# A change to a kernel

A Trainium2 kernel in raw Bass. Each change is traced through the code before it is run; then its result is given, and at the end why.

## The inputs

From the reference program:

~~~python
kernel_name = 'mk_conv_preact_d2_conv_nchw256_r2_3f93f1'
~~~

The reference program's inputs, by name, type and shape:

~~~text
x: float32 [2, 128, 32, 32]
L0_conv_Wq: float32 [8, 16, 16]
L0_conv_bq: float32 [8, 16]
L0_conv_Wk: float32 [8, 16, 16]
L0_conv_bk: float32 [8, 16]
L0_conv_Wv: float32 [8, 16, 16]
L0_conv_bv: float32 [8, 16]
L0_conv_Wp: float32 [8, 16, 16]
L0_conv_bp: float32 [8, 16]
L1_conv_conv_w: float32 [128, 1, 7, 7]
L1_conv_conv_b: float32 [128]
L1_conv_ln_g: float32 [128]
L1_conv_ln_b: float32 [128]
L1_conv_w1: float32 [128, 512]
L1_conv_b1: float32 [512]
L1_conv_w2: float32 [512, 128]
L1_conv_b2: float32 [128]
~~~

## The kernel

This version passes the check below. Parts that the changes do not touch are left out, as marked.

~~~python
from contextlib import ExitStack
import concourse.bass as bass
from concourse import mybir
F32 = mybir.dt.float32
BF16 = mybir.dt.bfloat16
F32R = mybir.dt.float32r
ACT = mybir.ActivationFunctionType
ALU = mybir.AluOpType
AX = mybir.AxisListType
P = 128
B = 2
HEADS, D = 8, 16
SIDE = 32
N = SIDE * SIDE
T = B * HEADS
NT = N // P
HALF = N // 2
PARTS = 2
TERMS = 3
STACK = TERMS * D
ROWS = STACK + PARTS
GROUP_ROWS = 64
CELLS = 3
Q_ORDER = (0, 0, 1)
K_ORDER = (0, 1, 0)
SCALE = float(D) ** -0.5
VW = 32
PR = 4
KS = 7
PAD = KS // 2
WIDE = SIDE + 2 * PAD
PADDED = WIDE * WIDE
SHIFTS = 4
CG = P // SHIFTS
GROUPS = P // CG
SPAN = 2
TAPS = GROUPS * KS * SPAN
HID = 4 * P
FC = HID // P
PE_RUNS = (7, 9)
DVE_TAPS = (12, 17)
PE_TAPS = tuple(n // SPAN * KS + n % SPAN * SHIFTS for n in PE_RUNS)
PE_ROWS = tuple(-(-n // SPAN) for n in PE_RUNS)
POOL_TAPS = KS * KS - PE_TAPS[0] - DVE_TAPS[0]
PIECES = ((0, 0, N), (1, 0, HALF), (1, HALF, N))
OUTPUTS = PIECES[:-1] + ((1, HALF, HALF + N // 4), (1, HALF + N // 4, N))
SPLIT = tuple(max(SIDE // 2, SIDE // 2 + n - 1 - PAD) for n in PE_ROWS)
TOP = tuple(n + PAD for n in SPLIT)
GN_EPS = 1e-5
LN_EPS = 1e-6
(C_GROUP, C_WQ, C_WK) = range(0, 3 * P, P)
(V_BQ, V_BK, V_BP, V_CB, V_G, V_B, V_B2, V_B1) = range(3 * P, 3 * P + 8)
C_SOON = V_B1 + FC
(C_WV, C_WP, C_ID, C_CENTRE, C_MEAN, C_ONES, C_MASK) = range(C_SOON, C_SOON + 7 * P, P)
C_TAPS = C_MASK + CG
C_CONV = C_TAPS + TAPS
C_DEN = C_CONV + KS * KS
C_LAST = C_DEN + P
C_END = C_LAST + P
AHEAD = 2 * NT - 3
LATER = 2
UT_AT = 128
GN_AT = 384
TURN_AT = 4
BANKS = (4, 5, 7)
LAST = (HEADS - 1) * D
FINISH = {(HEADS + 1, 0): ("proj", 0), (HEADS + 1, 2): ("proj", 1), (T - 2, 5): ("mean",), (T - 1, 0): ("var",)}
def uses_of_banks():
    uses = []
    for n in range(T * NT):
        t, j = divmod(n, NT)
        uses += [("half", n, c) for c in range(2)]
        if j == TURN_AT:
            uses.append(("turn", t))
        if (t, j) in FINISH:
            uses.append(FINISH[t, j])
    return uses
def rows_of(t):
    return t // 2 % 2 * GROUP_ROWS
def cell_of(t):
    return (t // 4 * 2 + t % 2) % CELLS * N
def last_in_cell(t):
    return max(s for s in range(t) if rows_of(s) == rows_of(t) and cell_of(s) == cell_of(t))
def build(nc, x, wpack, bvrow, ones3, w1, w2, out):
    pad_dram = nc.dram_tensor("pad_dram", (P, PADDED + SHIFTS), F32, kind="Internal").ap()
    uses = uses_of_banks()
    bank_of = {use: BANKS[n % len(BANKS)] for n, use in enumerate(uses)}
    previous = {use: uses[n - len(BANKS)] for n, use in enumerate(uses) if n >= len(BANKS)}
    with ExitStack() as ctx:
        def sb(name, shape, dt=F32):
            return ctx.enter_context(nc.sbuf_tensor(name, shape, dt))
        def sem(name):
            return ctx.enter_context(nc.semaphore(name))
        xs = sb("xs", [P, B, N])
        xn = sb("xn", [P, B, N])
        w = sb("w", [P, C_END])
        bv = sb("bv", [P, 1])
        bout = sb("bout", [P, 1])
        hl = sb("hl", [P, B, 2, PARTS, N], F32R)
        qs = sb("qs", [P, CELLS * N], F32R)
        ks = sb("ks", [P, CELLS * N], F32R)
        minus = sb("minus", [PARTS, N])
        yc2 = sb("yc2", [P, B, N])
        diag = sb("diag", [P, N])
        va = sb("va", [P, T * NT * VW])
        pr = sb("pr", [P, PR, N])
        mx = sb("mx", [P, 2, NT])
        mparts = sb("mparts", [P, 2, PARTS * NT], F32R)
        mrows = sb("mrows", [PARTS * NT, 2, P], F32R)
        u = sb("u", [P, 2, 2 * P])
        us = sb("us", [P, 2, 2 * P])
        rden = sb("rden", [P, 2, 2 * P])
        on = sb("on", [P, 2, 2 * P])
        rowsums = sb("rowsums", [P, SIDE, KS])
        inside = sb("inside", [P, N])
        nshift = sb("nshift", [P, B])
        oc = sb("oc", [P, B, N])
        x1 = xs
        xpad = sb("xpad", [P, PADDED + SHIFTS])
        xr = sb("xr", [P, GROUPS, PADDED + SHIFTS])
        wt = sb("wt", [P, TAPS, CG])
        gn_tiles = [[sb(f"gn{k}_{n}", [P, m]) for n, m in (("stats", 12), ("chan", 2), ("dev", 1), ("spread", 1),
                                                           ("vareps", 1), ("rstd", 1), ("mean", 1))]
                    for k in range(2 * B)]
        variance = sb("variance", [P, len(PIECES), N // 4])
        vareps = sb("vareps", [P, len(PIECES), NT])
        rstd = sb("rstd", [P, len(PIECES), NT])
        zeros = sb("zeros", [P, NT])
        power = sb("power", [P, NT])
        loaded = sb("loaded", [P, 1])
        warm = sb("warm", [P, HALF], BF16)
        b1s = sb("b1s", [P, FC])
        w1s = sb("w1s", [P, HID])
        w1g = sb("w1g", [P, HID])
        w2s = sb("w2s", [P, FC, P])
        ps = ctx.enter_context(nc.psum_tensor("ps", [P, 8, HALF], F32))
        sm = [ps[:, 2 * i:2 * i + 2, :].rearrange("p a n -> p (a n)") for i in range(2)]
        st = [ps[:, b, :] for b in (4, 5)]
        pv = ps[:, 6, :]
        mi = ps[:, 7, :]
        def bank(*use):
            return ps[:, bank_of[use], :]
        def mt_of(s):
            return (bank("turn", s - 1) if s else mi)[0:PARTS * NT, 0:P]
        def ut_of(t):
            return (bank("turn", t + 1) if t + 1 < T else mi)[:, UT_AT:UT_AT + 2 * P]
        def den_of(t):
            return us[:, t % 2, :] if t < T - 2 else ut_of(t)
        halves = [hl[:, b, :, :, :].rearrange("p i r n -> p (i r n)").bitcast(F32) for b in range(B)]
        spare = halves[1]
        acc = [spare[:, b * N:(b + 1) * N] for b in range(B)]
        acc_pool = halves[0][:, 0:N]
        product = halves[0][:, N:2 * N]
        y = [xn[:, b, :] for b in range(B)]
        yc = [yc2[:, b, :] for b in range(B)]
        sq = y
        yn = yc2
        hid = [halves[0].rearrange("p (f n) -> p f n", f=FC), pr]
        fin = [oc[:, b, :] for b in range(B)]
        lower = ps[:, 4:6, :].rearrange("p a n -> p (a n)")
        upper = ps[:, 6:8, :].rearrange("p a n -> p (a n)")
        projected = [sm, [upper, lower]]
        conv_out = sm[0]
        centred = sm[1]
        mlp_out = lower
        def var_out(k):
            return sm[0][:, 0:quarter(k)] if k == 0 else pv[:, P * k:P * k + quarter(k)]
        def scale_out(k):
            return sm[1] if k == 0 else mi
        def quarter(k):
            return (PIECES[k][2] - PIECES[k][1]) // 4
        def tiles(k):
            return (PIECES[k][2] - PIECES[k][1]) // P
        def var_turned(k):
            return sm[0][:, HALF:HALF + NT] if k == 0 else pv[:, 3 * P + NT * k:3 * P + NT * k + tiles(k)]
        out_v = pv[:, 0:2 * P]
        ident = w[:, C_ID:C_ID + P]
        centre = w[:, C_CENTRE:C_CENTRE + P]
        group = w[:, C_GROUP:C_GROUP + P]
        ones = w[:, C_ONES:C_ONES + P]
        def vec(c, n=1):
            return w[:, c:c + n]
        def image(tile):
            return tile.rearrange("p (a c) -> p a c", c=SIDE)
        def window(k, tap):
            _, lo, hi = PIECES[k]
            dy, dx = tap // KS, tap % KS
            return xpad[:, 0:PADDED].rearrange("p (a c) -> p a c", c=WIDE)[
                :, lo // SIDE + dy:hi // SIDE + dy, dx:dx + SIDE]
        def weight(tap):
            return w[:, C_CONV + tap:C_CONV + tap + 1]
        made = {}
        def S(name, b=None):
            full = name if b is None else f"{name}_{b}"
            if full not in made:
                made[full] = sem(full)
            return made[full]
        s_ready = sem("s_ready")
        max_done = sem("max_done")
        m_step = sem("m_step")
        mt_ready = sem("mt_ready")
        mt_done = sem("mt_done")
        s_mrow = [sem(f"s_mrow{r}") for r in range(2)]
        st_ready = sem("st_ready")
        exp_done = sem("exp_done")
        pv_done = sem("pv_done")
        u_ready = sem("u_ready")
        us_ready = sem("us_ready")
        ot_ready = sem("ot_ready")
        rd_ready = sem("rd_ready")
        ot_done = sem("ot_done")
        block = ctx.enter_context(nc.Block())
        def gn_out(n, k):
            where = bank(("mean", "var")[k]) if n == B else mi
            return where[:, GN_AT + 2 * n + k:GN_AT + 2 * n + k + 1]
        def gn_half(v, n, c, source, *arrived):
            v.wait_ge(*arrived)
            nc.vector.bn_stats(gn_tiles[n][0][:, 6 * c:6 * c + 6],
                               source[:, c * HALF:(c + 1) * HALF]).then_inc(S("gn_stats"), 1)
        def gn_shift(v, n):
            rs, mean = gn_tiles[n][5:7]
            v.wait_ge(S("gn_rstd"), n + 1)
            nc.vector.tensor_scalar(nshift[:, n - B:n - B + 1], mean[:, 0:1], rs[:, 0:1], -1.0, ALU.mult, ALU.mult)\
                .then_inc(S("gn_shift"), 1)
        def gn_aggregate(v, n):
            v.wait_ge(S("gn_stats"), 2 * n + 2)
            nc.vector.bn_aggr(gn_tiles[n][1][:, :], gn_tiles[n][0][:, :]).then_inc(S("gn_chan"), 1)
        def gn_spread(v, n):
            _, chan, dev, spread, _, _, mean = gn_tiles[n]
            v.wait_ge(S("gn_mean"), n + 1)
            v.wait_ge(S("gn_chan"), n + 1)
            nc.vector.tensor_copy(mean[:, :], gn_out(n, 0)).then_inc(S("gn_mean2"), 1)
            v.wait_ge(S("gn_mean2"), n + 1)
            nc.vector.tensor_tensor(dev[:, :], chan[:, 0:1], mean[:, :], ALU.subtract).then_inc(S("gn_dev"), 1)
            v.wait_ge(S("gn_dev"), n + 1)
            nc.vector.scalar_tensor_tensor(out=spread[:, :], in0=dev[:, :], scalar=dev[:, 0:1], in1=chan[:, 1:2],
                                           op0=ALU.mult, op1=ALU.add).then_inc(S("gn_spread"), 1)
        def gn_vareps(v, n):
            v.wait_ge(S("gn_var"), n + 1)
            nc.vector.tensor_scalar(gn_tiles[n][4][:, :], gn_out(n, 1), GN_EPS, None, ALU.add)\
                .then_inc(S("gn_ve"), 1)
        def gn_apply(v, n, source, dest, done):
            rs, mean = gn_tiles[n][5:7]
            v.wait_ge(S("gn_rstd"), n + 1)
            nc.vector.tensor_scalar(dest, source, mean[:, 0:1], rs[:, 0:1],
                                    ALU.subtract, ALU.mult).then_inc(done, 1)
        def gn_pe_mean(t, n):
            t.wait_ge(S("gn_chan"), n + 1)
            nc.tensor.matmul(gn_out(n, 0), group, gn_tiles[n][1][:, 0:1], start=True, stop=True)\
                .then_inc(S("gn_mean"), 1)
        def gn_pe_var(t, n):
            t.wait_ge(S("gn_spread"), n + 1)
            nc.tensor.matmul(gn_out(n, 1), group, gn_tiles[n][3][:, :], start=True, stop=True)\
                .then_inc(S("gn_var"), 1)
        def gn_pool(g, n):
            ve, rs = gn_tiles[n][4:6]
            g.wait_ge(S("gn_ve"), n + 1)
            nc.gpsimd.tensor_tensor(rs[:, :], ve[:, :], power[:, 0:1], ALU.pow).then_inc(S("gn_rstd"), 1)
        def stack(queue, i, t, n):
            order, dst = ((Q_ORDER, qs), (K_ORDER, ks))[i]
            queue.wait_ge(S(f"part{i}{n}", t // HEADS), 2 - t // HEADS)
            h = t % HEADS
            for g in range(TERMS):
                if order[g] == n:
                    queue.dma_start(
                        dst[rows_of(t) + g * D:rows_of(t) + (g + 1) * D, cell_of(t):cell_of(t) + N].bitcast(F32),
                        hl[h * D:(h + 1) * D, t // HEADS, i, n, :].bitcast(F32)).then_inc(S("stack", t), 16)
        inner = xpad[:, 0:PADDED].rearrange("p (a c) -> p a c", c=WIDE)[:, PAD:PAD + SIDE, PAD:PAD + SIDE]
        def x1_rows(b, lo, hi):
            return (image(x1[:, 0, :]) if b == 0 else inner)[:, lo // SIDE:hi // SIDE, :]
        @block.sync
        def _(sp):
# ... lines 273 to 296 left out
            def row_max(s):
                sp.wait_ge(mt_done, s + 1)
                sp.dma_start(qs[rows_of(s) + STACK:rows_of(s) + ROWS, cell_of(s):cell_of(s) + N].bitcast(F32)
                             .rearrange("r (i p) -> r i p", p=P),
                             mrows[:, s % 2, :].bitcast(F32)).then_inc(s_mrow[s % 2], 16)
            def next_stack(t):
                if t not in (2, 3, 4, 6):
                    sp.wait_ge(st_ready, 2 * NT * (last_in_cell(t) + 1))
                for n in range(PARTS):
                    stack(sp, 0, t, n)
                    stack(sp, 1, t, n)
            def ends(b, h):
                return ((0, TOP[b] * WIDE), (TOP[b] * WIDE, (SIDE + PE_ROWS[b] - 1) * WIDE))[h]
            def send_pad(b, h):
                lo, hi = ends(b, h)
                sp.wait_ge(S("xpad", b), h + 1)
                sp.dma_start(pad_dram[:, lo + h * (SHIFTS - 1):hi + SHIFTS - 1],
                             xpad[:, lo + h * (SHIFTS - 1):hi + SHIFTS - 1]).then_inc(S(f"pad_sent{h}", b), 16)
            def fill(b, h):
                lo, hi = ends(b, h)
                sp.wait_ge(S(f"pad_sent{h}", b), 16)
                for s in range(SHIFTS):
                    sp.dma_start(xr[s * CG:(s + 1) * CG, :, lo:hi],
                                 pad_dram[:, lo + s:hi + s].rearrange("(g c) n -> c g n", c=CG))\
                        .then_inc(S(f"rep{h}", b), 16)
            def fill_directly(b, h):
                lo, hi = ends(b, h)
                sp.wait_ge(S("xpad", b), h + 1)
                if h == 0:
                    sp.wait_ge(S("conv0", b - 1), 1)
                    sp.wait_ge(S("conv1", b - 1), 1)
                for s in range(SHIFTS):
                    for g in range(GROUPS):
                        sp.dma_start(xr[s * CG:(s + 1) * CG, g, lo:hi], xpad[g * CG:(g + 1) * CG, lo + s:hi + s])\
                            .then_inc(S(f"rep{h}", b), 16)
            def collect(t):
                b, h = divmod(t, HEADS)
                sp.wait_ge(ot_done, t + 1)
                for q in range(4):
                    sp.dma_start(oc[h * D:(h + 1) * D, b, 2 * P * q:2 * P * (q + 1)], on[q * VW:q * VW + D, t % 2, :])\
                        .then_inc(S("collected", t % 2), 16)
            row_max(0)
            for t in range(1, T):
# ... lines 340 to 344 left out
                if t == T - 5:
                    send_pad(0, 0)
                    send_pad(0, 1)
                elif t == T - 4:
                    fill(0, 0)
                elif t == T - 3:
                    fill(0, 1)
            collect(T - 2)
# ... lines 353 to 359 left out
        def _(g):
# ... lines 361 to 371 left out
            def split_max(s):
                r = s % 2
                if s >= 2:
                    g.wait_ge(mt_ready, s - 1)
                g.wait_ge(max_done, NT * s + NT)
                high, low = (mparts[:, r, n * NT:(n + 1) * NT] for n in range(PARTS))
                nc.gpsimd.tensor_copy(high, mx[:, r, :]).then_inc(m_step, 1)
                g.wait_ge(m_step, 2 * s + 1)
                nc.gpsimd.tensor_tensor(low, mx[:, r, :], high, ALU.subtract).then_inc(m_step, 1)
            def low_part(i):
                g.wait_ge(S(f"part{i}0", 1), 1)
                g.wait_ge(S(f"copied{i}"), 1)
                nc.gpsimd.tensor_tensor(hl[:, 1, i, 1, :], hl[:, 1, i, 1, :].bitcast(F32), hl[:, 1, i, 0, :].bitcast(F32),
                                        ALU.subtract).then_inc(S(f"part{i}1", 1), 1)
# ... lines 386 to 396 left out
            def add_in(n, to, what):
                if n:
                    g.wait_ge(S("inside"), n)
                else:
                    g.wait_ge(S("inside0"), 2)
                nc.gpsimd.tensor_tensor(to, to, what, ALU.add).then_inc(S("inside"), 1)
            def valid(d):
                return max(0, PAD - d), min(SIDE, SIDE + PAD - d)
            def taps_inside():
                nc.gpsimd.memset(rowsums[:, :, :], 0.0).then_inc(S("inside0"), 1)
                nc.gpsimd.memset(inside[:, :], 0.0).then_inc(S("inside0"), 1)
                for d in range(KS):
                    lo, hi = valid(d)
                    add_in(d, rowsums[:, lo:hi, :],
                           w[:, C_CONV + d * KS:C_CONV + (d + 1) * KS].rearrange("p (a d) -> p a d", a=1)
                           .broadcast_to([P, hi - lo, KS]))
                for d in range(KS):
                    lo, hi = valid(d)
                    add_in(KS + d, image(inside)[:, :, lo:hi], rowsums[:, :, d:d + 1].broadcast_to([P, SIDE, hi - lo]))
            def pad_image():
                g.wait_ge(S("xpad0"), 1)
                g.wait_ge(S("x1", 0), 2)
                nc.gpsimd.tensor_copy(inner, image(x1[:, 0, :])).then_inc(S("xpad", 0), 2)
            def conv_taps(lo, hi):
                for k in range(lo, hi):
                    tap = PE_TAPS[0] + DVE_TAPS[0] + k
                    if k == 0:
                        g.wait_ge(S("xpad", 0), 2)
                        nc.gpsimd.tensor_scalar(image(acc_pool), window(0, tap), weight(tap), 0.0, ALU.mult, ALU.add)\
                            .then_inc(S("pool_tap"), 1)
                    else:
                        g.wait_ge(S("pool_tap"), k)
                        nc.gpsimd.tensor_scalar(image(product), window(0, tap), weight(tap), 0.0, ALU.mult, ALU.add)\
# ... lines 430 to 432 left out
            def ln_pow(k):
                g.wait_ge(S("ln_ve"), k + 1)
                nc.gpsimd.tensor_tensor(rstd[:, k, 0:tiles(k)], vareps[:, k, 0:tiles(k)], power[:, 0:tiles(k)],
                                        ALU.pow).then_inc(S("ln_rstd"), 1)
# ... lines 437 to 455 left out
            ln_pow(2)
        @block.scalar
        def _(a):
            a.wait_ge(S("power"), 2)
            nc.scalar.activation(loaded[:, :], zeros[:, 0:1], ACT.Exp).then_inc(S("loaded"), 1)
            a.wait_ge(S("w_soon"), 16)
            a.wait_ge(S("va0"), 2)
            def values(b):
                a.wait_ge(S("projv", b), 1)
                for c in range(2):
                    for j in range(4):
                        last = nc.scalar.activation(
                            va[:, :].rearrange("p (t j v) -> p j t v", j=NT, v=VW)
                            [:, 4 * c + j, b * HEADS:(b + 1) * HEADS, 0:D],
                            st[c][:, j * P:(j + 1) * P].rearrange("p (h d) -> p h d", d=D), ACT.Copy)
                last.then_inc(S("va", b), 1)
            def copy_max(s):
                a.wait_ge(mt_ready, s + 1)
                if s >= 2:
                    a.wait_ge(s_mrow[s % 2], 16 * (s // 2))
                nc.scalar.activation(mrows[:, s % 2, :], mt_of(s), ACT.Copy).then_inc(mt_done, 1)
            for i in range(2):
                for c in range(2):
                    a.wait_ge(S(f"proj{i}", 0), c + 1)
                    cols = slice(c * HALF, (c + 1) * HALF)
                    nc.scalar.activation(hl[:, 0, i, 0, cols], sm[i][:, cols], ACT.Identity, bias=vec(V_BQ + i))\
                        .then_inc(S(f"part{i}0", 0), 1)
            for t in range(2):
                for n in range(PARTS):
                    stack(nc.scalar, 1, t, n)
            values(0)
            for i in range(2):
                a.wait_ge(S(f"proj{i}", 1), 2)
                nc.scalar.activation(hl[:, 1, i, 0, :], projected[1][i], ACT.Identity, bias=vec(V_BQ + i))\
                    .then_inc(S(f"part{i}0", 1), 1)
                nc.scalar.activation(hl[:, 1, i, 1, :].bitcast(F32), projected[1][i], ACT.Identity, bias=vec(V_BQ + i))\
                    .then_inc(S(f"copied{i}"), 1)
            copy_max(0)
            values(1)
            def copy_u(t):
                a.wait_ge(pv_done, NT * t + NT)
                if t >= 2:
                    a.wait_ge(ot_done, t - 1)
                nc.scalar.activation(u[:, t % 2, :], out_v, ACT.Copy).then_inc(u_ready, 1)
            def head(t, also={}):
                for j in range(NT):
                    n = NT * t + j
                    for c in range(2):
                        a.wait_ge(st_ready, 2 * n + c + 1)
                        if c == 0 and n >= PR:
                            a.wait_ge(pv_done, n - PR + 1)
                        nc.scalar.activation(pr[:, n % PR, c * HALF:(c + 1) * HALF], bank("half", n, c), ACT.Exp,
                                             scale=SCALE).then_inc(exp_done, 1)
                    if j == 0 and t:
                        copy_u(t - 1)
                    if j == TURN_AT and t + 1 < T:
                        copy_max(t + 1)
                        if t:
                            copy_turned(t - 1)
                    if j in also:
                        also[j]()
            def copy_turned(t):
                if t >= 2:
                    a.wait_ge(ot_done, t - 1)
                nc.scalar.activation(us[:, t % 2, :], ut_of(t), ACT.Copy).then_inc(us_ready, 1)
            def ln_square(k):
                b, lo, hi = PIECES[k]
                a.wait_ge(S("centred"), k + 1)
                nc.scalar.activation(sq[b][:, lo:hi], centred[:, lo:hi], ACT.Square).then_inc(S("sq"), 1)
            def ln_centred(k):
                b, lo, hi = PIECES[k]
                nc.scalar.activation(yc[b][:, lo:hi], centred[:, lo:hi], ACT.Copy).then_inc(S("yc"), 1)
            also = {T - 1: {4: lambda: ln_square(0), 5: lambda: ln_centred(0)}}
            for t in range(T):
                head(t, also.get(t, {}))
            def gelus(k, first=0, end=FC):
                b, lo, hi = PIECES[k]
                for f in range(first, end):
                    a.wait_ge(S("hid"), FC * k + f + 1)
                    a.wait_ge(S("b1"), 1)
                    nc.scalar.activation(hid[b][:, f, lo:hi], sm[f % 2][:, lo:hi], ACT.Gelu,
                                         bias=b1s[:, f:f + 1]).then_inc(S("gelu"), 1)
            copy_u(T - 1)
            gelus(0)
            ln_square(1)
            ln_centred(1)
            gelus(1, 0, 2)
            ln_square(2)
            ln_centred(2)
            gelus(1, 2)
            gelus(2)
        @block.vector
        def _(v):
            def low_part(i, c):
                v.wait_ge(S(f"part{i}0", 0), c + 1)
                cols = slice(c * HALF, (c + 1) * HALF)
                nc.vector.scalar_tensor_tensor(out=hl[:, 0, i, 1, cols], in0=sm[i][:, cols], scalar=vec(V_BQ + i),
                                               in1=hl[:, 0, i, 0, cols].bitcast(F32), op0=ALU.add, op1=ALU.subtract)\
                    .then_inc(S(f"part{i}1", 0), 1)
            for c in range(2):
                gn_half(v, 0, c, xs[:, 0, :], S(f"x_half{c}"), 16)
            gn_aggregate(v, 0)
            gn_spread(v, 0)
            gn_vareps(v, 0)
            gn_apply(v, 0, xs[:, 0, :], xn[:, 0, :], S("xn", 0))
            for c in range(2):
                gn_half(v, 1, c, xs[:, 1, :], S("x_1"), 16)
            gn_aggregate(v, 1)
            v.wait_ge(S("w_soon"), 16)
            low_part(0, 0)
            gn_spread(v, 1)
            low_part(0, 1)
            low_part(1, 0)
            gn_vareps(v, 1)
            low_part(1, 1)
            gn_apply(v, 1, xs[:, 1, :], xn[:, 1, :], S("xn", 1))
            v.wait_ge(S("value_bias"), 1)
            nc.vector.tensor_tensor(bout[:, :], mi[:, GN_AT + 4 * B:GN_AT + 4 * B + 1], vec(V_BP), ALU.add)\
                .then_inc(S("bout"), 1)
            def maxima(s, i):
                v.wait_ge(s_ready, NT * s + (i + 1))
                if i == 0 and s >= 2:
                    v.wait_ge(m_step, 2 * s - 2)
                nc.vector.tensor_reduce(mx[:, s % 2, i:i + 1], sm[(NT * s + i) % 2], AX.X, ALU.max).then_inc(max_done, 1)
            def normalise(t):
                r = t % 2
                if t < T - 2:
                    v.wait_ge(us_ready, t + 1)
                else:
                    v.wait_ge(ot_ready, t + 1)
                if t >= 2:
                    v.wait_ge(S("collected", r), 64 * (t // 2))
                nc.vector.reciprocal(rden[:, r, :], den_of(t)).then_inc(rd_ready, 1)
                v.wait_ge(rd_ready, t + 1)
                nc.vector.tensor_tensor(on[:, r, :], u[:, r, :], rden[:, r, :], ALU.mult).then_inc(ot_done, 1)
            def head(t, also={}):
                for j in range(NT):
                    maxima(*divmod(NT * t + j + AHEAD, NT))
                    if j == TURN_AT and t:
                        normalise(t - 1)
                    if j in also:
                        also[j]()
            def residual(c):
                v.wait_ge(S("projp", 0), c + 1)
                cols = slice(c * HALF, (c + 1) * HALF)
                nc.vector.scalar_tensor_tensor(out=x1[:, 0, cols], in0=bank("proj", c), scalar=bout[:, 0:1], in1=xs[:, 0, cols],
                                               op0=ALU.add, op1=ALU.add).then_inc(S("x1", 0), 1)
            def conv_taps(k, lo, hi=None):
                b, first, end = PIECES[k]
                before = DVE_TAPS[b] * (k - b)
                sums = image(acc[b][:, first:end])
                for n in range(lo, DVE_TAPS[b] if hi is None else min(hi, DVE_TAPS[b])):
                    tap = PE_TAPS[b] + n
                    if n == 0:
                        v.wait_ge(S("xpad", b), 2)
                        if b == 0:
                            v.wait_ge(S("stack", T - 1), 16 * 2 * TERMS)
                        nc.vector.tensor_scalar(sums, window(k, tap), weight(tap), 0.0, ALU.mult, ALU.add)\
                            .then_inc(S("dve_tap", b), 1)
                    else:
                        v.wait_ge(S("dve_tap", b), before + n)
                        nc.vector.scalar_tensor_tensor(out=sums, in0=window(k, tap), scalar=weight(tap), in1=sums,
                                                       op0=ALU.mult, op1=ALU.add).then_inc(S("dve_tap", b), 1)
            def border(b):
                v.wait_ge(S("gn_shift"), b + 1)
                v.wait_ge(S("inside"), 2 * KS)
                if b:
                    v.wait_ge(S("scale"), 1)
                nc.vector.tensor_scalar(diag[:, :], inside[:, :], nshift[:, b:b + 1], vec(V_CB), ALU.mult, ALU.add)\
                    .then_inc(S("border"), 1)
            def conv_sum(k):
                b, lo, hi = PIECES[k]
                rs = gn_tiles[B + b][5][:, 0:1]
                v.wait_ge(S("dve_tap", b), DVE_TAPS[b] * (k - b + 1))
                if b == 0:
                    v.wait_ge(S("pool_tap"), POOL_TAPS)
                    nc.vector.tensor_tensor(acc[0], acc[0], acc_pool, ALU.add).then_inc(S("acc"), 1)
                    v.wait_ge(S("acc"), 1)
                v.wait_ge(S("border"), b + 1)
                nc.vector.scalar_tensor_tensor(out=acc[b][:, lo:hi], in0=acc[b][:, lo:hi], scalar=rs, in1=diag[:, lo:hi],
                                               op0=ALU.mult, op1=ALU.add).then_inc(S("scaled"), 1)
                v.wait_ge(S("scaled"), k + 1)
                v.wait_ge(S(f"conv{lo // HALF}", b), 1)
                v.wait_ge(S(f"conv{hi // HALF - 1}", b), 1)
                nc.vector.scalar_tensor_tensor(out=y[b][:, lo:hi], in0=conv_out[:, lo:hi], scalar=rs, in1=acc[b][:, lo:hi],
                                               op0=ALU.mult, op1=ALU.add).then_inc(S("y"), 1)
            def ln_copy(k):
                v.wait_ge(S("ln_var"), k + 1)
                nc.vector.tensor_copy(variance[:, k, 0:quarter(k)], var_out(k)).then_inc(S("ln_row"), 1)
            def ln_eps(k):
                v.wait_ge(S("ln_turned"), k + 1)
                nc.vector.tensor_scalar(vareps[:, k, 0:tiles(k)], var_turned(k), LN_EPS, None, ALU.add)\
                    .then_inc(S("ln_ve"), 1)
            def ln_diag(k):
                v.wait_ge(S("ln_rstd"), k + 1)
                if k:
                    v.wait_ge(S("scale"), k)
                nc.vector.tensor_tensor(
                    diag[:, 0:tiles(k) * P].rearrange("p (i c) -> p i c", c=P),
                    ident.rearrange("p (a c) -> p a c", a=1).broadcast_to([P, tiles(k), P]),
                    rstd[:, k, 0:tiles(k)].rearrange("p (i a) -> p i a", a=1).broadcast_to([P, tiles(k), P]), ALU.mult)\
                    .then_inc(S("diag"), 1)
            def ln_apply(k):
                b, lo, hi = PIECES[k]
                v.wait_ge(S("scale"), k + 1)
                v.wait_ge(S("yc"), k + 1)
                nc.vector.tensor_tensor(yn[:, b, lo:hi], yc[b][:, lo:hi], scale_out(k)[:, 0:hi - lo], ALU.mult)\
                    .then_inc(S("yn"), 1)
            def output(k):
                for b, lo, hi in OUTPUTS[k:] if k == len(PIECES) - 1 else OUTPUTS[k:k + 1]:
                    v.wait_ge(S("mlp"), k + 1)
                    nc.vector.scalar_tensor_tensor(out=image(fin[b][:, lo:hi]), in0=image(mlp_out[:, lo:hi]),
                                                   scalar=vec(V_B2), in1=x1_rows(b, lo, hi),
                                                   op0=ALU.add, op1=ALU.add).then_inc(S("fin"), 1)
            def residual_padded(c):
                lo, hi = (0, SPLIT[1] * SIDE) if c == 0 else (SPLIT[1] * SIDE, N)
                if c == 0:
                    v.wait_ge(S("pool_tap"), POOL_TAPS)
                    v.wait_ge(S("dve_tap", 0), DVE_TAPS[0])
                    for h in range(2):
                        v.wait_ge(S(f"pad_sent{h}", 0), 16)
                    v.wait_ge(S("projp", 1), 4)
                nc.vector.scalar_tensor_tensor(out=inner[:, lo // SIDE:hi // SIDE, :], in0=image(lower[:, lo:hi]),
                                               scalar=bout[:, 0:1], in1=image(xs[:, 1, lo:hi]),
                                               op0=ALU.add, op1=ALU.add).then_inc(S("xpad", 1), 1)
            for k in range(AHEAD):
                maxima(*divmod(k, NT))
            also = {HEADS + 1: {1: lambda: residual(0), 3: lambda: residual(1)}}
            for t in range(T - 2):
                head(t, also.get(t, {}))
            for k in range(NT * (T - 2) + AHEAD, NT * T):
                maxima(*divmod(k, NT))
            for c in range(2):
# ... lines 689 to 742 left out
        def _(t_):
            def project(b, i, lo=0, hi=2):
                t_.wait_ge(S("xn", b), 1)
                if b:
                    t_.wait_ge(*((S("va", 0), 1) if i else (S("bout"), 1)))
                for c in range(lo, hi):
                    last = nc.tensor.matmul(projected[b][i][:, c * HALF:(c + 1) * HALF], vec(C_WQ + i * P, P),
                                            xn[:, b, c * HALF:(c + 1) * HALF], start=True, stop=True)
                    last.then_inc(S(f"proj{i}", b), 1)
            def project_v(b, lo, hi):
                t_.wait_ge(S("w"), 16)
                if b:
                    t_.wait_ge(S("copied1"), 1)
                for j in range(lo, hi):
                    o = st[j // 4][:, (j % 4) * P:(j % 4 + 1) * P]
                    last = nc.tensor.matmul(o, xn[:, b, j * P:(j + 1) * P], vec(C_WV, P), start=True, stop=True)
                if hi == NT:
                    last.then_inc(S("projv", b), 1)
            def value_bias():
                t_.wait_ge(S("bv"), 16)
                t_.wait_ge(S("w"), 16)
                t_.wait_ge(S("gn_ve"), B)
                nc.tensor.matmul(mi[:, GN_AT + 4 * B:GN_AT + 4 * B + 1], vec(C_WP, P), bv[:, :], start=True, stop=True)\
                    .then_inc(S("value_bias"), 1)
            def keep_busy(n):
                for _ in range(n):
                    nc.tensor.matmul(pv, warm[:, 0:P], warm[:, :], start=True, stop=True)
            t_.wait_ge(S("warm"), 1)
            keep_busy(11)
            t_.wait_ge(S("w_soon"), 16)
            gn_pe_mean(t_, 0)
            keep_busy(2)
            gn_pe_var(t_, 0)
            keep_busy(5)
            project(0, 0)
            gn_pe_mean(t_, 1)
            project(0, 1)
            gn_pe_var(t_, 1)
            keep_busy(9)
            def scores(k, c):
                s, i = divmod(k, NT)
                if c == 0:
                    if k >= 2:
                        t_.wait_ge(max_done, k - 1)
                    if i == 0:
                        t_.wait_ge(S("stack", s), 16 * 2 * TERMS)
                rows = slice(rows_of(s), rows_of(s) + STACK)
                last = nc.tensor.matmul(sm[k % 2][:, c * HALF:(c + 1) * HALF],
                                        qs[rows, cell_of(s) + i * P:cell_of(s) + (i + 1) * P],
                                        ks[rows, cell_of(s) + c * HALF:cell_of(s) + (c + 1) * HALF],
                                        start=True, stop=True)
                if c == 1:
                    last.then_inc(s_ready, 1)
            def free(*use):
                if use not in previous:
                    return
                kind, *of = previous[use]
                if kind == "half":
                    n, c = of
                    t_.wait_ge(exp_done, 2 * n + c + 1)
                elif kind == "turn":
                    t_.wait_ge(mt_done, min(of[0] + 2, T))
                    if T - 1 > of[0] > 0:
                        t_.wait_ge(us_ready, of[0])
                    elif of[0]:
                        t_.wait_ge(ot_done, of[0])
                elif kind == "proj":
                    t_.wait_ge(S("x1", 0), of[0] + 1)
                elif kind == "mean":
                    t_.wait_ge(S("gn_mean2"), B + 1)
                elif kind == "var":
                    t_.wait_ge(S("gn_ve"), B + 1)
            def turn_max(s):
                t_.wait_ge(m_step, 2 * s + 2)
                nc.tensor.transpose(mt_of(s), mparts[:, s % 2, :].bitcast(F32), ident).then_inc(mt_ready, 1)
            def denominators(t):
                t_.wait_ge(u_ready, t + 1)
                nc.tensor.matmul(ut_of(t), vec(C_DEN, P), u[:, t % 2, :], start=True, stop=True).then_inc(ot_ready, 1)
            def scores_t(n, c):
                t, j = divmod(n, NT)
                free("half", n, c)
                if j == 0 and c == 0:
                    t_.wait_ge(s_mrow[t % 2], 16 * (t // 2 + 1))
                rows = slice(rows_of(t), rows_of(t) + ROWS)
                nc.tensor.matmul(bank("half", n, c), ks[rows, cell_of(t) + j * P:cell_of(t) + (j + 1) * P],
                                 qs[rows, cell_of(t) + c * HALF:cell_of(t) + (c + 1) * HALF],
                                 start=True, stop=True).then_inc(st_ready, 1)
            def times_v(n):
                t, j = divmod(n, NT)
                if j == 0 and t:
                    t_.wait_ge(u_ready, t)
                t_.wait_ge(exp_done, 2 * n + 2)
                for q in range(4):
                    last = nc.tensor.matmul(out_v[q * VW:(q + 1) * VW, :], va[:, n * VW:(n + 1) * VW],
                                            pr[:, n % PR, 2 * P * q:2 * P * (q + 1)],
                                            start=(j == 0), stop=(j == NT - 1))
                last.then_inc(pv_done, 1)
            def both_scores(n):
                for c in range(2):
                    scores_t(n, c)
                    if n + AHEAD < NT * T:
                        scores(n + AHEAD, c)
            def head(t, also=()):
                for j in range(NT):
                    n = NT * t + j
                    both_scores(n)
                    if j == TURN_AT:
                        free("turn", t)
                        if t:
                            denominators(t - 1)
                        if t + 1 < T:
                            turn_max(t + 1)
                    if (t, j) in FINISH:
                        finish(*FINISH[t, j])
                    if j % 2 == 0 and n:
                        times_v(n - 2)
                        times_v(n - 1)
                    for at, function, *arguments in also:
                        if at == j:
                            function(*arguments)
            def finish(kind, *of):
                free(kind, *of)
                if kind == "proj":
                    for r in range(2):
                        t_.wait_ge(S("collected", r), 64 * HEADS // 2)
                    nc.tensor.matmul(bank("proj", *of), vec(C_WP, P), oc[:, 0, of[0] * HALF:(of[0] + 1) * HALF],
                                     start=True, stop=True).then_inc(S("projp", 0), 1)
                elif kind == "mean":
                    gn_pe_mean(t_, B)
                elif kind == "var":
                    gn_pe_var(t_, B)
            for i in range(2):
                t_.wait_ge(S(f"part{i}1", 0), 2)
            value_bias()
            keep_busy(18)
            for k in range(AHEAD):
                for c in range(2):
                    scores(k, c)
# ... lines 881 to 898 left out
            for t in range(T - 2):
                head(t)
            def conv(b, half, lo, hi):
                if lo == 0:
                    t_.wait_ge(S(f"rep{half}", b), 16 * SHIFTS * (GROUPS if b else 1))
                    if b == 0:
                        t_.wait_ge(S("wt"), 1)
# ... lines 906 to 914 left out
                if hi == PE_RUNS[b]:
                    last.then_inc(S(f"conv{half}", b), 1)
            def first_bias():
                t_.wait_ge(S("w12"), 32)
                t_.wait_ge(max_done, NT * T)
                for f in range(FC):
                    last = nc.tensor.matmul(sm[1][:, f:f + 1], w1s[:, f * P:(f + 1) * P], vec(V_B), start=True, stop=True)
                last.then_inc(S("lnb"), 1)
            def banks(k):
                _, lo, hi = PIECES[k]
                return [slice(c, c + HALF) for c in range(lo, hi, HALF)]
            def centre_out(k):
                b = PIECES[k][0]
                t_.wait_ge(S("y"), k + 1)
                t_.wait_ge(S("b1"), 1)
                for cols in banks(k):
                    last = nc.tensor.matmul(centred[:, cols], centre, y[b][:, cols], start=True, stop=True)
                last.then_inc(S("centred"), 1)
            def ln_var(k):
                b, lo, _ = PIECES[k]
                t_.wait_ge(S("sq"), k + 1)
                if k == 2:
                    t_.wait_ge(S("ln_ve"), 2)
                for q in range(4):
                    last = nc.tensor.matmul(var_out(k)[q * VW:(q + 1) * VW, :], w[:, C_MEAN:C_MEAN + VW],
                                            sq[b][:, lo + q * quarter(k):lo + (q + 1) * quarter(k)],
                                            start=True, stop=True)
                last.then_inc(S("ln_var"), 1)
            def ln_turn(k):
                t_.wait_ge(S("ln_row"), k + 1)
                for n in range(quarter(k) // P):
                    last = nc.tensor.matmul(var_turned(k).rearrange("p (q n) -> p q n", n=quarter(k) // P)[:, :, n],
                                            variance[:, k, n * P:(n + 1) * P], ident[:, 0:P:VW],
                                            start=True, stop=True)
                last.then_inc(S("ln_turned"), 1)
            def ln_scale(k):
                t_.wait_ge(S("diag"), k + 1)
                t_.wait_ge(*((S("yn"), 2) if k == 2 else (S("yc"), k + 1)))
                for c in range(len(banks(k))):
                    last = nc.tensor.matmul(scale_out(k)[:, c * HALF:(c + 1) * HALF], ones,
                                            diag[:, c * HALF:(c + 1) * HALF], start=True, stop=True)
                last.then_inc(S("scale"), 1)
            def mlp(k, f, c=None):
                b = PIECES[k][0]
                if f == 0:
                    t_.wait_ge(S("yn"), k + 1)
                    t_.wait_ge(S("w1g"), 1)
                elif f >= 2:
                    t_.wait_ge(S("gelu"), FC * k + f - 1)
                for n, cols in enumerate(banks(k)):
                    if c is None or c == n:
                        last = nc.tensor.matmul(sm[f % 2][:, cols], w1g[:, f * P:(f + 1) * P],
                                                yn[:, b, cols], start=True, stop=True)
                if c != 0:
                    last.then_inc(S("hid"), 1)
            def mlp_down(k, f):
                b = PIECES[k][0]
                t_.wait_ge(S("gelu"), FC * k + f + 1)
                if f == 0:
                    if k:
                        t_.wait_ge(S("fin"), 1)
                    else:
                        t_.wait_ge(S("xpad", 1), 2)
                for cols in banks(k):
                    last = nc.tensor.matmul(mlp_out[:, cols], w2s[:, f, :], hid[b][:, f, cols],
                                            start=(f == 0), stop=(f == FC - 1), skip_group_check=True)
                if f == FC - 1:
                    last.then_inc(S("mlp"), 1)
            units = PE_RUNS[0]
            quads = [(conv, 0, n // units, n % units, n % units + 1) for n in range(2 * units)]
            head(T - 2, [(5, first_bias)] + [(3 + n // 3, *quads[n]) for n in range(2 * units)])
            head(T - 1, [(3, centre_out, 0), (6, ln_var, 0), (7, ln_turn, 0)])
            times_v(NT * T - 2)
            times_v(NT * T - 1)
            for r in range(2):
                t_.wait_ge(S("collected", r), 64 * (HEADS - r))
            for c in range(2):
                nc.tensor.matmul(lower[:, c * HALF:(c + 1) * HALF], w[0:LAST, C_WP:C_WP + P],
                                 oc[0:LAST, 1, c * HALF:(c + 1) * HALF], start=True, stop=False, skip_group_check=True)
            denominators(T - 1)
            ln_scale(0)
            t_.wait_ge(ot_done, T)
            for n, q in enumerate((0, 2, 1, 3)):
                if n == 2:
                    t_.wait_ge(S("projp", 1), 2)
                nc.tensor.matmul(lower[:, 2 * P * q:2 * P * (q + 1)], w[q * VW:(q + 1) * VW, C_LAST:C_LAST + P],
                                        on[q * VW:(q + 1) * VW, (T - 1) % 2, :], start=False, stop=True,
                                        skip_group_check=True).then_inc(S("projp", 1), 1)
            mlp(0, 0)
            mlp(0, 1)
            mlp(0, 2)
            gn_pe_mean(t_, B + 1)
            mlp(0, 3, 0)
            mlp(0, 3, 1)
            mlp_down(0, 0)
            gn_pe_var(t_, B + 1)
            for f in range(1, FC):
                mlp_down(0, f)
            units = PE_RUNS[1]
            conv(1, 0, 0, units)
            conv(1, 1, 0, 2)
            centre_out(1)
            conv(1, 1, 2, 4)
            ln_var(1)
            conv(1, 1, 4, 5)
            ln_turn(1)
            conv(1, 1, 5, units)
            ln_scale(1)
            mlp(1, 0)
            mlp(1, 1)
            centre_out(2)
            mlp(1, 2)
            ln_var(2)
            mlp(1, 3)
            ln_turn(2)
            for f in range(0, FC - 1):
                mlp_down(1, f)
            ln_scale(2)
            for f in range(FC - 1, FC):
                mlp_down(1, f)
            mlp(2, 0)
            mlp(2, 1)
            for f in range(2, FC):
                mlp(2, f)
                mlp_down(2, f - 2)
            for f in range(2, FC):
                mlp_down(2, f)
    return nc
def kernel(**inputs):
    import numpy as np
    import concourse.bacc as bacc
    from concourse.bass_utils import run_bass_kernel_spmd
    def get(name):
        return np.ascontiguousarray(inputs[name])
    def heads_on_diagonal(m):
        full = np.zeros((P, P), m.dtype)
        for h in range(HEADS):
            full[h * D:(h + 1) * D, h * D:(h + 1) * D] = m[h].T
        return full
    f32 = np.float32
    eye = np.eye(P, dtype=f32)
    centre = (eye - np.full((P, P), 1.0 / P, f32)).astype(f32)
    in_group = np.kron(np.eye(P // 4, dtype=f32), np.full((4, 4), 0.25, f32))
    mask = np.tile(np.eye(CG, dtype=f32), (SHIFTS, 1))
# ... lines 1059 to 1084 left out
    args = [nc.dram_tensor(n, a.shape, mybir.dt.from_np(a.dtype), kind="ExternalInput").ap()
            for n, a in arrays.items()]
    out = nc.dram_tensor("out", (B, P, N), F32, kind="ExternalOutput").ap()
    build(nc, *args, out)
    r = run_bass_kernel_spmd(nc, [arrays], core_ids=[0])
    return r.results[0]["out"].reshape(B, P, SIDE, SIDE)
~~~

## The check

Each version is built for the chip and then run in the instruction-level simulator with its race detector on. The run must end, and the outputs must be finite and agree with the reference within bounds. A version can fail by a data race, a semaphore race, a deadlock, NaN or inf, wrong values, a read of memory that it has not written, or a refusal by the build. The simulator fills memory that was never written with NaN and refuses most reads of bytes that still belong to an earlier tile.

## Change 1, to the kernel above

~~~diff
--- before.py
+++ after.py
@@ -108,7 +108,6 @@
         mparts = sb("mparts", [P, 2, PARTS * NT], F32R)
         mrows = sb("mrows", [PARTS * NT, 2, P], F32R)
         u = sb("u", [P, 2, 2 * P])
-        us = sb("us", [P, 2, 2 * P])
         rden = sb("rden", [P, 2, 2 * P])
         on = sb("on", [P, 2, 2 * P])
         rowsums = sb("rowsums", [P, SIDE, KS])
@@ -145,7 +144,7 @@
         def ut_of(t):
             return (bank("turn", t + 1) if t + 1 < T else mi)[:, UT_AT:UT_AT + 2 * P]
         def den_of(t):
-            return us[:, t % 2, :] if t < T - 2 else ut_of(t)
+            return ut_of(t)
         halves = [hl[:, b, :, :, :].rearrange("p i r n -> p (i r n)").bitcast(F32) for b in range(B)]
         spare = halves[1]
         acc = [spare[:, b * N:(b + 1) * N] for b in range(B)]
@@ -205,7 +204,6 @@
         exp_done = sem("exp_done")
         pv_done = sem("pv_done")
         u_ready = sem("u_ready")
-        us_ready = sem("us_ready")
         ot_ready = sem("ot_ready")
         rd_ready = sem("rd_ready")
         ot_done = sem("ot_done")
@@ -510,14 +508,8 @@
                         copy_u(t - 1)
                     if j == TURN_AT and t + 1 < T:
                         copy_max(t + 1)
-                        if t:
-                            copy_turned(t - 1)
                     if j in also:
                         also[j]()
-            def copy_turned(t):
-                if t >= 2:
-                    a.wait_ge(ot_done, t - 1)
-                nc.scalar.activation(us[:, t % 2, :], ut_of(t), ACT.Copy).then_inc(us_ready, 1)
             def ln_square(k):
                 b, lo, hi = PIECES[k]
                 a.wait_ge(S("centred"), k + 1)
@@ -579,10 +571,7 @@
                 nc.vector.tensor_reduce(mx[:, s % 2, i:i + 1], sm[(NT * s + i) % 2], AX.X, ALU.max).then_inc(max_done, 1)
             def normalise(t):
                 r = t % 2
-                if t < T - 2:
-                    v.wait_ge(us_ready, t + 1)
-                else:
-                    v.wait_ge(ot_ready, t + 1)
+                v.wait_ge(ot_ready, t + 1)
                 if t >= 2:
                     v.wait_ge(S("collected", r), 64 * (t // 2))
                 nc.vector.reciprocal(rden[:, r, :], den_of(t)).then_inc(rd_ready, 1)
@@ -802,10 +791,8 @@
                     t_.wait_ge(exp_done, 2 * n + c + 1)
                 elif kind == "turn":
                     t_.wait_ge(mt_done, min(of[0] + 2, T))
-                    if T - 1 > of[0] > 0:
-                        t_.wait_ge(us_ready, of[0])
-                    elif of[0]:
-                        t_.wait_ge(ot_done, of[0])
+                    if of[0]:
+                        t_.wait_ge(rd_ready, of[0])
                 elif kind == "proj":
                     t_.wait_ge(S("x1", 0), of[0] + 1)
                 elif kind == "mean":
~~~

### Trace

1. The diff, hunk by hunk.
 - The SBUF tile `us` (2 x 256 fp32 per partition) is removed.
 - `den_of(t)` always returns `ut_of(t)`, columns 128:384 of a PSUM bank.
 - Semaphore `us_ready` is removed.
 - The scalar queue loses `copy_turned(t - 1)`, with its wait `ot_done >= t - 1` and its increment of `us_ready`.
 - `normalise(t)` on the vector queue waits `ot_ready >= t + 1` for every t.
 - `free` for a previous "turn" use waits `rd_ready >= of[0]` in place of `us_ready` or `ot_done`.

2. Names. Is a removed name still used? `us` occurred in `den_of` and `copy_turned`. `us_ready` occurred in `copy_turned`, `normalise` and `free`. All of these are edited, and `copy_turned` has no printed caller left. SBUF use only shrinks.

3. Operand legality. `nc.vector.reciprocal(rden[:, r, :], den_of(t))` has one PSUM input, 256 fp32 columns on 128 partitions, and an SBUF output. VectorE may read PSUM. This form already ran for t = 14 and 15. Nothing is refused here.

4. Bytes and values. Does the reciprocal see finished denominators? `denominators(t)` runs `nc.tensor.matmul(ut_of(t), ...).then_inc(ot_ready, 1)`, with the increment on the matmul itself. The vector queue waits for t + 1. Normalise(0) needs `ot_ready` 1, normalise(7) needs 8 and normalise(15) needs 16. The data dependency is complete.

5. Reuse of the bank after the read. In `uses_of_banks`, head 0 gives 16 halves and a turn at index 10, so turn 0 uses `BANKS[10 % 3]`, bank 5. Head 1 begins at index 17 and its turn is index 27, bank 4. The next use of bank 4 is index 30, half (n=14, c=0). Its `free` sees previous ("turn", 1) and waits `mt_done >= 3` and `rd_ready >= 1`. The reciprocal of normalise(0) gives `rd_ready` 1, and nothing reads the PSUM tile after it. For turn 14 the index is 17*14 + 10 + 2 = 250, bank 5, and the wait is `rd_ready >= 14`, from normalise(13). Turn 15 is index 269, bank 7, and holds ut_of(14). Later reuse is therefore protected.

6. Could the new wait close a cycle? PE at n = 14 waits for DVE to reach normalise(0). DVE gets there after maxima(8+4+13 = 25), which waits `s_ready >= 26`, that is scores(25). PE issues scores(25) in both_scores(12), before the turn. Normalise(0) then needs `ot_ready` 1, from `denominators(0)` at the same turn. At t = 14, normalise(13) also waits `collected` 64 * 6 on slot 1, which is collect(11) and its predecessors. The SP loop that issues most collects is left out, but DVE had that same wait before. No cycle appears in the printed lines.

7. The removed scalar wait. Did the `ot_done` wait in `copy_turned` also protect `u`? `copy_u` has its own: `if t >= 2: a.wait_ge(ot_done, t - 1)`. `on` keeps its `collected` wait. Both stay guarded.

8. Other accesses to the same bank while the reciprocal reads. At head t, j = 4, PE runs `free("turn", t)`, `denominators(t - 1)`, then `turn_max(t + 1)`. The first matmul writes ut_of(t-1), which is bank("turn", t), columns 128:384. The transpose writes mt_of(t+1), which is bank("turn", s - 1) = bank("turn", t), columns 0:128 on partitions 0:16. It is one bank. At t = 1 that is bank 4: columns 128:384 for ut_of(0), columns 0:128 for mt_of(2).

9. Is the reciprocal ordered against the transpose? Normalise(0) waits only `ot_ready >= 1`, met when the first matmul completes. The transpose is queued directly behind it and waits `m_step >= 2 * 2 + 2 = 6`. Split_max(2) needs `max_done` 24, which is maxima 0..23, and DVE has passed those before maxima(25) and normalise(0). So `m_step` 6 may arrive before or during the reciprocal. The transpose waits for nothing from normalise. In the other direction, normalise has no wait on `mt_ready`. Its preceding maxima(25) waits on scores issued before the turn, and maxima(24) waits `m_step >= 4`. None follows the transpose.

10. So a TensorE write on partitions 0:16 and a VectorE read on partitions 0:128 of bank 4 are unordered. They share quadrant 0. The Trainium skill's PSUM page says two engines touching one bank and quadrant at once collide even at disjoint columns, and that the hardware does not arbitrate.

11. The scalar read as well. `copy_max(2)` waits `mt_ready >= 3`, then reads mt_of(2) in bank 4, partitions 0:16. Nothing relates it to the reciprocal of normalise(0), so a ScalarE read and a VectorE read of the same bank and quadrant are unordered too. The same PSUM page counts reads against reads as collisions.

12. Did the previous code have this overlap? `copy_turned(t - 1)` stood after `copy_max(t + 1)` on the scalar queue. That wait on `mt_ready` came after the transpose, which follows the denominators on PE, whose matmuls complete in program order. Both reads were on one engine. The direct read existed only for t >= T - 2. For t = 14 the bank is turn 15, where `if t + 1 < T` skips the transpose; for t = 15 it is `mi`. The direct reads there had no partner in the bank.

13. Repetition. For t = 7 PE does denominators(6) then turn_max(8), and DVE does normalise(6) on the same bank. The last case is t = 14: denominators(13), turn_max(15) and copy_max(15) against normalise(13) in bank 5. The overlap is open in heads 1 to 14.

14. Tail. `denominators(15)` writes `mi`, which is bank 7, where ut_of(14) lived. PE first waits `collected` 512 on slot 0, which includes collect(14), hence after normalise(14). That closes.

15. Weighing. Values and reuse are sound, names resolve and no cycle shows. What remains is the unordered sharing of a PSUM bank in quadrant 0: reciprocal against transpose, and reciprocal against `copy_max`. It is first met at head 1, with a matmul and a transpose issued back to back and a 256-column read triggered by the first. No semaphore orders these on any schedule, so the forecast is a PSUM bank conflict reported as a data race.

Verdict before the run: it fails with a data race (chance of passing: 5 in 100).

### Result

The version failed with a data race.

~~~text
PsumBankConflict: PSUM bank conflict (core 0): DVE READ(ps) and the earlier PE WRITE(ps) both use PSUM bank 4, partitions 0-31, and nothing orders them: the earlier instruction is PE instruction #204 and engine DVE is only synchronized with PE instructions through #203.
Prior Instruction I-2312 :  PE Matmult wait:S[m_step]>=6 out=[dt.float32@ps_set+2048:[[4096, 16], [1, 128]]] in=[dt.float32@w_set+651:[[1556, 128], [1, 128]], dt.float32@mparts_set:[[32, 128], [1, 16]]] start_tensor_calc=True stop_tensor_calc=True is_transpose=True tile_size=(128, 32) tile_position=(0, 0)  update:S[mt_ready]++1
Current Instruction I-1506 : DVE Reciprocal wait:S[ot_ready]>=1 out=[dt.float32@rden_set:[[512, 128], [1, 256]]] in=[dt.float32@ps_set+2176:[[4096, 128], [1, 256]]]  update:S[rd_ready]++1
~~~

## Trying a fix

Step 9 found this race: PE #203 is `denominators(0)`, `S[ot_ready]>=1` releases the Reciprocal of `normalise(0)`, and #204, waiting `S[m_step]>=6`, is `turn_max(2)`, all in bank 4. Steps 11 and 13 extend it, so each reciprocal must follow `copy_max(t + 2)`.

~~~diff
--- before.py
+++ after.py
@@ -573,4 +573,5 @@
                 r = t % 2
                 v.wait_ge(ot_ready, t + 1)
+                v.wait_ge(mt_done, min(t + 3, T))
                 if t >= 2:
                     v.wait_ge(S("collected", r), 64 * (t // 2))
~~~

`mt_done` t + 3 comes from `copy_max(t + 2)`, after its transpose, so both partners precede the reciprocal. `us_ready` used to follow the same copy, so this wait brings no new dependency; `min` caps it at 16 for the last two. For t up to 12 DVE has already issued maxima 8t + 25, beyond the 8t + 24 that `split_max(t + 2)` needs. The remaining risk is PE waiting on `rd_ready`, with `collected` behind it in partly hidden queues. Chance of passing: 92 in 100.

The patched version passed the check.

The run confirms that the wait on `mt_done` removes the conflict and that no deadlock follows; the patched version was not run on a chip. It cures the fault and keeps `us` removed. "each reciprocal must follow `copy_max(t + 2)`" is too strong: for t = 14 and 15 there is no such copy, and order in either direction would do.

## Why change 1 failed

The deciding rule is bank by quadrant, from the Trainium skill's PSUM page: disjoint columns do not help. Before the change, ScalarE copied the denominators to `us` after `copy_max(t + 1)`, whose wait `mt_ready >= s + 1` put that copy after the transpose, and VectorE read SBUF for all but the last two heads. The page gives `PSUM_COLLISION` and mostly wrong read data when accesses overlap in time, so a chip can be harmed (not run).

The trace in hindsight. Steps 8 to 10 decided it, and they hold: one bank, the reciprocal released by the first matmul, and nothing that orders it against the transpose.

Step 11's second conflict, `copy_max(2)` on ScalarE against the reciprocal, was not reported. The code supports it, and the patched version closes it as well, because `mt_done` is incremented by that copy.

Step 13's last case, `normalise(13)`, rests on left-out lines: the printed vector loop ends with `range(T - 2)`, so its last call is `normalise(12)`. The failing run stopped at head 1. The patched version keeps the `rd_ready` wait in `free` and ran to the end, which bears out step 6's finding of no cycle, with the added wait in place.

To carry over. When a staging copy out of PSUM is removed and another engine reads the bank directly, list every other engine's access to that bank and quadrant, disjoint columns included, and find what orders each against the new read. A wait on one matmul does not cover the transpose queued behind it.
